# A change to a kernel

A Trainium2 kernel in raw Bass. Each change is traced through the code before it is run; then its result is given, and at the end why.

## The inputs

The reference program's inputs, by name, type and shape:

~~~text
x: float32 [3125, 256]
src: int32 [100000]
dst: int32 [100000]
edge_attr_32: float32 [100000, 32]
edge_type_3: int32 [100000]
L0_gnn_W_layer: float32 [256, 256]
L0_gnn_b_layer: float32 [256]
L0_gnn_w_a1: float32 [1, 256]
L0_gnn_b_a1: float32 [1]
L0_gnn_w_a2: float32 [1, 256]
L0_gnn_b_a2: float32 [1]
L0_ffn_attention_mask: float32 [8, 1, 1, 256]
L0_ffn_wr: float32 [256, 1]
L0_ffn_br: float32 [1]
L0_ffn_w1: float32 [256, 1024]
L0_ffn_b1: float32 [1024]
L0_ffn_w2: float32 [1024, 256]
L0_ffn_b2: float32 [256]
L1_gnn_weights: float32 [3, 3, 256, 256]
L1_gnn_roots: float32 [3, 256, 256]
L1_gnn_biases: float32 [3, 256]
L1_gnn_edge_w: float32 [32, 256]
L1_gnn_edge_b: float32 [256]
L1_ffn_Wr: float32 [256, 8]
L1_ffn_br: float32 [8]
L1_ffn_W1: float32 [8, 256, 512]
L1_ffn_b1: float32 [8, 512]
L1_ffn_W2: float32 [8, 512, 256]
L1_ffn_b2: float32 [8, 256]
L1_ffn_gamma: float32 [256]
L1_ffn_beta: float32 [256]
~~~

## The kernel

This version passes the check below. Parts that the changes do not touch are left out, as marked.

~~~python
import math
from contextlib import ExitStack
import concourse.bass as bass
from concourse import mybir
FP32 = mybir.dt.float32
BF16 = mybir.dt.bfloat16
FP16 = mybir.dt.float16
INT32 = mybir.dt.int32
ALU = mybir.AluOpType
ACT = mybir.ActivationFunctionType
X_AXIS = mybir.AxisListType.X
ds = bass.ds
P = 128
N = 3125
D = 256
NT = -(-N // P)
NP_ = NT * P
LAST = N - (NT - 1) * P
E = 100000
EP, EC = 125, 800
# ... lines 21 to 33 left out
XG = 4
# ... lines 35 to 41 left out
W_SRC, W_SEG = 32, 33
RW = 34
# ... lines 44 to 46 left out
def build(nc, t, out):
    ctx = ExitStack()
    with ctx:
# ... lines 50 to 52 left out
        def S(name):
            if name not in sems:
                sems[name] = ctx.enter_context(nc.semaphore(name))
            return sems[name]
# ... lines 57 to 62 left out
        def landed_before(l, h):
            return (64 * turns_G(h) if h < 5 else 0) + l * 64 * ((TB // 4 - h + XG - 1) // XG)
# ... lines 65 to 76 left out
            def did(self, ins):
                ins.then_inc(S(self.name), 1)
                self.n += 1
# ... lines 80 to 97 left out
        sort_mem = sb("sort_mem", [P, 7 * EC])
        keyA, keyB = (sort_mem[:EP, k * EC // 2:(k + 1) * EC // 2].bitcast(BF16) for k in range(2))
        dstm, segp = (sort_mem[:EP, (1 + k) * EC:(2 + k) * EC] for k in range(2))
        itemB = sort_mem[:EP, 3 * EC:5 * EC].rearrange("p (c e) -> p c e", c=2)
        tileA = sort_mem[:EP, 5 * EC:6 * EC]
        addrB = sort_mem[:, 6 * EC:7 * EC].bitcast(INT32)
        winpA, winpB = sb("winpA", [1, TA // 4], INT32), sb("winpB", [1, TB // 4], INT32)
# ... lines 105 to 120 left out
        raw = [acc_mem[:EP, k * EC:(k + 1) * EC].bitcast(INT32) for k in range(5)]
# ... lines 122 to 135 left out
        fill = acc_mem[:, o:o + 8 * RW]; o += 8 * RW
# ... lines 137 to 143 left out
        sent_at = acc_mem[:EP, o:o + SENT].bitcast(INT32); o += SENT
# ... lines 145 to 150 left out
        erec_mem = xnt_mem[:EP, o:o + 40 * RW]; o += 40 * RW
# ... lines 152 to 155 left out
        slot_i, row_i = (xnt_mem[:EP, o + k * 20:o + (k + 1) * 20].bitcast(INT32) for k in range(2)); o += 40
# ... lines 157 to 174 left out
        gidx = z(3136, 20, INT32).rearrange("p (h k) -> p h k", h=5)
# ... lines 176 to 186 left out
        stB = sort_mem[:, 0:80 * RW].rearrange("p (u c w) -> p u c w", u=4, c=20)
        stB_i = sort_mem[:, 80 * RW:80 * RW + 80].bitcast(INT32).rearrange("p (u c) -> p u c", u=4)
        assert 80 * RW + 80 <= 6 * EC
# ... lines 190 to 196 left out
        w_row = acc_mem[:, 0:NP_]
        o = NP_
# ... lines 199 to 201 left out
        seen = acc_mem[:, o:o + NP_ // 2].bitcast(BF16); o += NP_ // 2
        ycol = acc_mem[:, o:o + 2 * D].rearrange("p (h d) -> p h d", h=2); o += 2 * D
        assert o <= acc_end
        xt = xt_mem[:, 0:2 * NP_].rearrange("p (k n) -> p k n", k=2)
# ... lines 206 to 214 left out
        rec_mem = [x_mem[:, 16 * D + k * 4 * RW:16 * D + (k + 1) * 4 * RW] for k in range(TURN)]
        rec, reci = ([(m_ if dt == FP32 else m_.bitcast(dt)).rearrange("p (k w) -> p k w", k=4) for m_ in rec_mem]
                     for dt in (FP32, INT32))
# ... lines 218 to 227 left out
        winB = sort_mem[0:1, 16 * D:16 * D + TB].bitcast(INT32)
        winB4 = winB.rearrange("p (a b) -> p a b", b=4)
        xg = [m_[:, k * 4 * D:(k + 1) * 4 * D].rearrange("p (k d) -> p k d", k=4)
              for m_ in (sort_mem,) for k in range(XG)]
        ew = [x_mem[:, k * 4 * D:(k + 1) * 4 * D].rearrange("p (k d) -> p k d", k=4) for k in range(EW)]
        turned = sort_mem[:, 0:8 * D].rearrange("p (h n) -> p h n", h=2)
        flat = sort_mem[:, 8 * D:16 * D].rearrange("p (h m d) -> p h m d", h=2, m=4)
# ... lines 235 to 238 left out
        recB_d = dram("recB_d", [P * TB, RW])
        recA_d = dram("recA_d", [P * TA, 2])
        edge_d = dram("edge_d", [EP, EC * RW])
        h_d = dram("h_d", [NP_, HC])
        pay_d = dram("pay_d", [P, TA * HC])
        x_d = dram("x_d", [NP_, D])
        ew_d = dram("ew_d", [P, TB * D])
        x2_d = dram("x2_d", [NP_, D])
        tok_d = dram("tok_d", [1, NP_])
# ... lines 248 to 259 left out
        def _(sp):
# ... lines 261 to 278 left out
            for q in range(0, TB // 8, 27):
                n = min(27, TB // 8 - q)
                sp.dma_start(rows8[:, q:q + n, :], fill.rearrange("p (a c) -> p a c", a=1).broadcast_to([P, n, 8 * RW]))\
# ... lines 282 to 299 left out
            def stage_edges(n):
                for u in range(4):
# ... lines 302 to 305 left out
                    sp.dma_start(stB[:EP, u, :, :].rearrange("p c w -> p (c w)"),
                                 edge_d[:, ds(i * 20 * RW, 20 * RW)]).then_inc(S(f"fed{4 + u}"), 16)
# ... lines 308 to 324 left out
            for l in range(LAYERS):
# ... lines 326 to 332 left out
                if l == 0:
                    sp.wait_ge(S("edge_w_ready"), 1)
                    sp.wait_ge(S("x2_moved"), 16)
                def feed(Q):
                    h = Q % TURN
                    if Q >= TURN:
                        if l == 0:
                            sp.wait_ge(S("attr_packed"), Q - TURN + 1)
                        x_ = (Q - TURN) % XG
                        sp.wait_ge(S(f"landed{x_}"), landed_before(l, x_) + (Q - TURN) // XG * 64 + 64)
                        sp.wait_ge(S("seg_ready"), l * QB + Q - TURN + 1)
                    sp.dma_start(rec[h].rearrange("p k w -> p (k w)"),
                                 recs[:, Q * 4 * RW:(Q + 1) * 4 * RW]).then_inc(S(f"fed{h}"), 16)
                def store_ew(Q):
                    sp.wait_ge(S("ew_copied"), 2 * Q + 2)
                    sp.dma_start(ew_d[:, Q * 4 * D:(Q + 1) * 4 * D], ew[Q % EW].rearrange("p k d -> p (k d)"))\
                        .then_inc(S(f"ew_moved{Q % EW}"), 16)
                def load_ew(Q):
                    if Q < EW:
                        sp.wait_ge(S(f"ew_moved{Q}"), kept_before(l, Q))
                    sp.wait_ge(S("multiplied"), l * 2 * QB + max(0, 2 * Q - 2 * EW + 2))
                    sp.dma_start(ew[Q % EW].rearrange("p k d -> p (k d)"), ew_d[:, Q * 4 * D:(Q + 1) * 4 * D])\
                        .then_inc(S(f"ew_moved{Q % EW}"), 16)
                lag = LAG if l == 0 else EW
                for Q in range(QB + lag):
                    if Q < QB:
                        feed(Q)
                    if Q >= lag and l == 0:
                        store_ew(Q - lag)
                    elif Q >= lag:
                        load_ew(Q - lag)
            sp.wait_ge(S("multiplied"), LAYERS * 2 * QB)
            sp.wait_ge(S("seg_ready"), LAYERS * QB)
            sp.wait_ge(S("rec_turned"), QB)
            sp.dma_start(x_sb, x2_d.rearrange("(t p) d -> p t d", p=P)).then_inc(S("x2_moved"), 16)
            sp.wait_ge(S("x3_ready"), 1)
            sp.dma_start(wr_sb, t["L1_ffn_Wr"].rearrange("(k p) e -> p k e", p=P)).then_inc(S("gate_w_loaded"), 16)
            sp.dma_start(gate[0:1, 0:8], t["L1_ffn_br"].rearrange("(a e) -> a e", a=1)).then_inc(S("gate_w_loaded"), 16)
            for k, name in ((2, "L1_ffn_gamma"), (3, "L1_ffn_beta")):
                sp.dma_start(vecs[:, k, :], t[name].rearrange("(a d) -> a d", a=1).broadcast_to([P, D]))\
                    .then_inc(S("norm_w_loaded"), 16)
            sp.wait_ge(S("chosen"), 1)
            for c in range(2):
                e = sp.value_load(gate[0:1, 62 + c:63 + c].bitcast(INT32), min_val=0, max_val=NE - 1)
                sp.dma_start(w1_sb[:, :, c * FE:(c + 1) * FE],
                             t["L1_ffn_W1"][ds(e, 1), :, :].rearrange("e (k p) f -> p (e k) f", p=P)).then_inc(S("moe_w_loaded"), 16)
                sp.dma_start(w2_sb[:, 4 * c:4 * c + 4, :],
                             t["L1_ffn_W2"][ds(e, 1), :, :].rearrange("e (j p) d -> p (e j) d", p=P)).then_inc(S("moe_w_loaded"), 16)
                sp.dma_start(b1_sb[:, 4 * c:4 * c + 4],
                             t["b1_moe"][ds(e, 1), :, :].rearrange("e p j -> p (e j)")).then_inc(S("moe_w_loaded"), 16)
                sp.dma_start(vecs[:, c, :], t["L1_ffn_b2"][ds(e, 1), :].broadcast_to([P, D])).then_inc(S("moe_w_loaded"), 16)
            for t0 in range(0, NT, 5):
                sp.wait_ge(S("out_ready"), t0 // 5 + 1)
                if t0 + 5 < NT:
                    sp.dma_start(out[t0 * P:(t0 + 5) * P, :].rearrange("(t p) d -> p t d", p=P), x_sb[:, t0:t0 + 5, :])\
                        .then_inc(S("out_stored"), 16)
            sp.dma_start(out[(NT - 5) * P:(NT - 1) * P, :].rearrange("(t p) d -> p t d", p=P), x_sb[:, NT - 5:NT - 1, :])\
                .then_inc(S("out_stored"), 16)
            sp.dma_start(out[(NT - 1) * P:N, :], x_sb[0:LAST, NT - 1, :]).then_inc(S("out_stored"), 16)
            sp.wait_ge(S("out_stored"), 96)
            sp.wait_ge(S("x_loaded"), 32)
            sp.wait_ge(S("layer_w_loaded"), 16 * 13)
        @block.gpsimd
        def _(pool):
            g = nc.gpsimd
            g.memset(x_sb[:, NT - 1, :], 0.0).then_inc(S("x_zeroed"), 1)
            g.memset(fill, 0.0).then_inc(S("p_const"), 1)
            g.iota(iota, pattern=[[1, P]], base=0, channel_multiplier=0,
                   allow_small_or_imprecise_dtypes=True).then_inc(S("p_const"), 1)
            g.iota(iota_b, pattern=[[1, P]], base=0, channel_multiplier=0,
                   allow_small_or_imprecise_dtypes=True).then_inc(S("p_const"), 1)
            g.iota(iota_col, pattern=[[1, 1]], base=0, channel_multiplier=1,
                   allow_small_or_imprecise_dtypes=True).then_inc(S("p_const"), 1)
            g.iota(iotaT, pattern=[[1, TB]], base=0, channel_multiplier=0,
                   allow_small_or_imprecise_dtypes=True).then_inc(S("p_const"), 1)
            g.memset(ones, 1.0).then_inc(S("p_const"), 1)
            g.memset(ones_b, 1.0).then_inc(S("p_const"), 1)
            g.memset(zeros, 0.0).then_inc(S("p_const"), 1)
            g.memset(pick, 0.0).then_inc(S("p_const"), 1)
            g.memset(tri_b, 1.0).then_inc(S("p_const"), 1)
# ... lines 413 to 419 stand in the diff
            for c in range(SENT):
                u = c // 20 % 4
                if c >= 80 and c % 20 == 0:
                    pool.wait_ge(S(f"edges_put{u}"), c // 80 * 320)
                pool.indirect_dma_start(
                    out=recA_d, out_offset=bass.IndirectOffsetOnAxis(ap=sent_at[:, c:c + 1], axis=0),
                    in_=sent[:, c, :], in_offset=None).then_inc(S(f"edges_put{u}"), 16)
            def gather_h(i, quads=10):
                for j in range(quads):
                    h, turn, Q = j % 5, 2 * i + j // 5, 10 * i + j
                    if due(turn * 16):
                        pool.wait_ge(S(f"kept{h}"), turn * 16)
                    if due(Q - 4):
                        pool.wait_ge(S("a2_kept"), Q - 4)
                    pool.wait_ge(S("gidx_staged"), Q + 1)
                    pool.sem_inc(S("passed_pool"), 1)
                    for k in range(4):
                        pool.indirect_dma_start(
                            out=pay[:, h, k, :], out_offset=None, in_=h_d,
                            in_offset=bass.IndirectOffsetOnAxis(ap=gidx[:, h, k:k + 1], axis=0))\
                            .then_inc(S(f"landed{h}"), 16)
            pool.wait_ge(S("h_stored"), 16)
            looped(pool, TA // 40, gather_h)
            gather_h(TA // 40, TA // 4 % 10)
            def scatter_edges(n):
                for u in range(4):
                    pool.wait_ge(S(f"fed{4 + u}"), n * 32 + 32)
                    pool.sem_inc(S("passed_pool"), 1)
                    for k in range(20):
                        pool.indirect_dma_start(
                            out=recB_d, out_offset=bass.IndirectOffsetOnAxis(ap=stB_i[:EP, u, k:k + 1], axis=0),
                            in_=stB[:EP, u, k, :], in_offset=None).then_inc(S(f"edges_put{u}"), 16)
            looped(pool, BODIES // 4, scatter_edges)
            for l in range(LAYERS):
                if l == 0:
                    pool.wait_ge(S("x2_ready"), 1)
                    for u in range(4):
                        pool.wait_ge(S(f"edges_put{u}"), BODIES // 4 * 320 + SENT * 4)
                    g.memset(acc_mem, 0.0).then_inc(S("acc_zeroed"), 1)
                if l:
                    pool.wait_ge(S("flat_ready"), (l - 1) * NT + NT)
                    g.memset(acc_mem[:, 0:38 * AC], 0.0).then_inc(S("acc_zeroed"), 1)
                pool.wait_ge(S("state_stored"), l * 80 + 80)
                pool.wait_ge(S("x2_moved"), 16)
                def gather_x(i, quads=TURN):
                    for h in range(quads):
                        Q = TURN * i + h
                        pool.wait_ge(S(f"fed{h}"), fed_before(l, h) + i * 16 + 16)
                        if due(2 * Q - 2 * XG + 2):
                            pool.wait_ge(S("multiplied"), l * 2 * QB + 2 * Q - 2 * XG + 2)
                        pool.sem_inc(S("passed_pool"), 1)
# ... lines 471 to 477 stand in the diff
        @block.scalar
        def _(act):
            a = nc.scalar
            attr = t["edge_attr_32"].rearrange("(p e) f -> p (e f)", e=EC)
            def sqrt_of_var(n):
                if due(n):
                    act.wait_ge(S("var_ready"), n)
                a.activation(sd, sd, ACT.Sqrt).then_inc(S("std_ready"), 1)
            def load_attr(i, h):
                if due(i - 1):
                    act.wait_ge(S("attr_hi"), 3 * i - 3)
                    if not isinstance(i, int):
                        act.sem_inc(S("passed"), 1)
                act.dma_start(attr_in[:, h, :, :].rearrange("p c f -> p (c f)"),
                              attr[:, ds(i * 640, 640)]).then_inc(S(f"attr_loaded{h}"), 16)
            def store_base(s):
                nb = s["nb"]
                act.wait_ge(S("base_ready"), s["n"] + 1)
                for k in range(3):
                    act.dma_start(s["base_d"][k, :].rearrange("(k j b) -> j k b", j=100, b=nb),
                                  base_p[k][:100, :8 * nb].rearrange("j (k b) -> j k b", b=nb)).then_inc(S("base_stored"), 16)
                act.wait_ge(S("base_stored"), s["n"] * 48 + 48)
            def load_rows(i, h):
                if due(4 * i + 2 * h - 2):
                    act.wait_ge(S("ranked"), GROUPS_A + 4 * i + 2 * h - 2)
                rows = baseB_d[:, ds((2 * i + h) * 10 * BKT_B, 10 * BKT_B)].rearrange("s (k c) -> s k c", k=2)
                act.dma_start(kringL[EP:, 2 * h:2 * h + 2, :5 * BKT_B], rows).then_inc(S(f"row{h}"), 16)
            def make_records(i, h, n):
                act.wait_ge(S(f"attr_loaded{h}"), n * 16 + 16)
                if due(n):
                    act.wait_ge(S(f"edges_stored{h}"), n * 16)
                a.activation(erec[:, h, :, 0:F_ATTR], attr_in[:, h, :, :], ACT.Copy).then_inc(S("attr_hi"), 1)
                a.activation(erec[:, h, :, W_SRC].bitcast(INT32), itemB[:, 0, ds(i * 20, 20)].bitcast(INT32), ACT.Copy)\
                    .then_inc(S("attr_hi"), 1)
                a.activation(erec[:, h, :, W_SEG], itemB[:, 1, ds(i * 20, 20)], ACT.Copy).then_inc(S("attr_hi"), 1)
            def store_edges(i, h):
                act.wait_ge(S("attr_hi"), 3 * i + 3)
                if not isinstance(i, int):
                    act.sem_inc(S("passed"), 1)
                act.dma_start(edge_d[:, ds(i * 20 * RW, 20 * RW)],
                              erec[:, h, :, :].rearrange("p c w -> p (c w)")).then_inc(S(f"edges_stored{h}"), 16)
            act.wait_ge(S("p_const"), 12)
            store_base(SORT_B)
            store_base(SORT_A)
            act.dma_start(held[EP:, :], baseA_d).then_inc(S("held_rows"), 16)
            sqrt_of_var(1)
            def put_values(Q, h):
                act.wait_ge(S("lo_ready"), Q + 1)
                if due(4 * Q - 4):
                    act.wait_ge(S("column_put"), 4 * Q - 4)
                for k in range(4):
                    c = ds(4 * Q + k + SENT, 1)
                    a.activation(lput[:, h, k, 0, :], lone[:, h, k, :], ACT.Copy, scale=dstm[:, c]).then_inc(S("values_put"), 1)
                    a.activation(lput[:, h, k, 1, :], lone[:, h, k, :], ACT.Copy, scale=segp[:, c]).then_inc(S("values_put"), 1)
            def put_pair(i):
                for h in range(2):
                    put_values(2 * i + h, h)
            looped(act, PUT // 8, put_pair)
            def stage_quad(Q, h, turn):
                if due(Q - 4):
                    act.wait_ge(S("v_ready"), Q - 4)
                if due(turn * 64):
                    act.wait_ge(S(f"landed{h}"), turn * 64)
                act.sem_inc(S("passed"), 1)
                a.activation(gidx[:, h, :], recA[:, ds(Q * 4, 4), 0], ACT.Copy).then_inc(S("act_stepG"), 1)
                a.activation(gseg[:, h, :], recA[:, ds(Q * 4, 4), 1], ACT.Copy).then_inc(S("act_stepG"), 1)
                act.wait_ge(S("act_stepG"), Q * 2 + 2)
                act.sem_inc(S("passed"), 1)
                act.sem_inc(S("gidx_staged"), 1)
            def gather_side(n):
                for u in range(2):
                    i = 2 * n + u
                    first, last = isinstance(i, int) and i == 0, isinstance(i, int) and i == BODIES - 1
                    stage_quad(5 * i, 0, i)
                    if not first and not last:
                        load_attr(i + 1, 1 - u)
                    stage_quad(5 * i + 1, 1, i)
                    stage_quad(5 * i + 2, 2, i)
                    if not first:
                        for h in range(2):
# ... lines 558 to 616 left out
            def hidden(n, func):
# ... lines 618 to 629 left out
                chunk(6, 0, NP_ - 6 * 512)
# ... lines 631 to 647 left out
            act.dma_start(w_row, tok_d.broadcast_to([P, NP_])).then_inc(S("router_row"), 16)
# ... lines 649 to 730 left out
        def _(pe):
# ... lines 732 to 902 left out
            def two_products(n):
# ... lines 904 to 929 left out
                up(6, NP_ - 6 * 512)
                down(5, 1, 512)
                down(6, 0, NP_ - 6 * 512)
# ... lines 933 to 1027 left out
        def _(dve):
            v = nc.vector
            st = Steps(dve, "dve_step")
            dve.wait_ge(S("p_const"), 12)
# ... lines 1032 to 1039 left out
            st.did(v.tensor_copy(itemB[:, 0, :].bitcast(INT32), src_i))
# ... lines 1041 to 1051 left out
            def count(s):
# ... lines 1053 to 1078 left out
                ti = small[:nb, 2:3].bitcast(INT32)
                st.run(v.tensor_scalar(ti, cum[:nb, EC - 1:EC], 127.0, None, ALU.add))
                st.run(v.tensor_single_scalar(small[:nb, 3:4].bitcast(INT32), ti, 7, ALU.logical_shift_right))
                v.tensor_copy(small[:nb, 1:2], small[:nb, 3:4].bitcast(INT32)).then_inc(S("tiles_ready"), 1)
# ... lines 1083 to 1112 left out
                upper = winge[0:1, :T // 4].bitcast(INT32)
# ... lines 1114 to 1371 left out
                        flush_A(Q - 1, 1, wins)
                    if more:
                        logit_leak(Q + 1, (h + 1) % 2)
                    if more:
                        logit_less(Q + 1, (h + 1) % 2)
                    if not first:
                        flush_A(Q - 1, 2, wins)
                        flush_A(Q - 1, 3, wins)
            for q in range(3):
                onehot(q, q)
            logit(0, 0)
            looped(dve, TA // 16, attend)
            attend(TA // 16, TA // 4 % 4)
            wins = windows(TA // 4 - 1, winpA, BKT_A + 1)
            for k in range(4):
                flush_A(TA // 4 - 1, k, wins)
            dve.wait_ge(S("flushed"), TA)
            st.run(v.tensor_scalar(rs, acc[:, 0:NT, D], 0.0, None, ALU.is_equal))
            st.run(v.tensor_tensor(rs, rs, acc[:, 0:NT, D], ALU.add))
            st.run(v.reciprocal(rs, rs))
            for tt in range(NT):
                st.did(v.scalar_tensor_tensor(x_sb[:, tt, :], acc[:, tt, :D], rs[:, tt:tt + 1], x_sb[:, tt, :],
                                              ALU.mult, ALU.add))
            st.settle()
            dve.sem_inc(S("x1_ready"), 1)
            def token_tile(n, tt):
                dve.wait_ge(S("tok_done"), n * NT + tt + 1)
                y = ycol[:, tt % 2, :]
                v.tensor_tensor(y, bank[4 + tt % 4][:, :D], vecs[:, 1, :], ALU.add).then_inc(S("tok_added"), 1)
                dve.wait_ge(S("tok_added"), n * NT + tt + 1)
                return y
            layer_norm(2, xn, "xn2_ready", group=5)
            dve.wait_ge(S("mod_v_loaded"), 48)
            for t0 in range(0, NT, 5):
                st.run(v.tensor_tensor(dots, xn[:, t0:t0 + 5, :], vecs[:, 0:1, :].broadcast_to([P, 5, D]), ALU.mult))
                st.run(v.tensor_reduce(tok_w[:, t0:t0 + 5], dots, X_AXIS, ALU.add))
            st.did(v.tensor_scalar(real, iota_col, float(LAST), None, ALU.is_lt))
            st.did(v.tensor_scalar(low, iota, iota_col, None, ALU.is_lt))
            st.run(v.tensor_scalar(tok_w, tok_w, br_sb, None, ALU.add))
            st.run(v.tensor_scalar(tok_w[:, NT - 1:], tok_w[:, NT - 1:], real, None, ALU.mult))
            st.run(v.tensor_scalar(coef[:, 0:1], real, -1.0, 3.0e38, ALU.add, ALU.mult))
            st.run(v.tensor_tensor(tok_w[:, NT - 1:], tok_w[:, NT - 1:], coef[:, 0:1], ALU.add))
            dve.sem_inc(S("router_ready"), 1)
            dve.wait_ge(S("router_pe"), 1)
            st.run(v.tensor_copy(w_turn[:NT, :], bank[7][:NT, :P]))
            dve.sem_inc(S("router_turned"), 1)
            dve.wait_ge(S("router_row"), 16)
            st.run(v.memset(n_gt, 0.0))
            for tt in range(NT):
                w_ = tok_w[:, tt:tt + 1]
                for c, (lo_, n_, op) in enumerate(((0, tt * P, ALU.is_ge), (tt * P, NP_ - tt * P, ALU.is_gt))):
                    if n_:
                        st.run(v.scalar_tensor_tensor(seen[:, :n_], w_row[:, lo_:lo_ + n_], w_, ones[:, 0:1].broadcast_to([P, n_]),
                                                      op, ALU.mult, accum_out=n_gt[:, c, tt:tt + 1]))
                st.run(v.scalar_tensor_tensor(seen[:, :P], w_row[:, tt * P:(tt + 1) * P], w_, low, ALU.is_equal, ALU.mult,
                                              accum_out=n_gt[:, 2, tt:tt + 1]))
                cf = coef[:, tt:tt + 1]
                st.run(v.tensor_tensor(cf, n_gt[:, 0, tt:tt + 1], n_gt[:, 1, tt:tt + 1], ALU.add))
                st.run(v.tensor_tensor(cf, cf, n_gt[:, 2, tt:tt + 1], ALU.add))
                st.run(v.scalar_tensor_tensor(cf, cf, float(TOPK), w_, ALU.is_lt, ALU.mult))
                y = token_tile(0, tt)
                st.run(v.scalar_tensor_tensor(y, y, cf, xn[:, tt, :], ALU.mult, ALU.add))
                st.run(v.tensor_tensor(x_sb[:, tt, :], x_sb[:, tt, :], y, ALU.add))
                norm_stats(x_sb, tt)
            st.settle()
            dve.sem_inc(S("x2_ready"), 1)
            dve.wait_ge(S("edge_w_loaded"), 80)
            st.did(v.memset(one16, 1.0))
            st.run(v.tensor_copy(wb, be_f))
            st.run(v.tensor_tensor(be_r, be_f, wb, ALU.subtract))
            st.run(v.tensor_copy(be_p[0], be_r))
            st.run(v.tensor_tensor(be_p[1], be_r, be_p[0], ALU.subtract))
            row = small[:, 0:1].bitcast(INT32)
            st.run(v.tensor_copy(row, iota_col))
            st.run(v.tensor_single_scalar(row, row, 31, ALU.bitwise_and))
            st.run(v.tensor_copy(small[:, 1:2], row))
            for c in range(3):
                st.run(v.tensor_scalar(small[:, 2 + c:3 + c], small[:, 1:2], float(c), None, ALU.is_equal))
            st.run(v.tensor_scalar(wb, wb, small[:, 2:3], None, ALU.mult))
            for c in range(2):
                st.run(v.scalar_tensor_tensor(wb, be_p[c], small[:, 3 + c:4 + c], wb, ALU.mult, ALU.add))
            st.did(v.memset(msg[:, :, :, D:AC], 1.0))
            dve.wait_ge(S("acc_zeroed"), 1)
            for k in range(4):
                st.run(v.tensor_scalar(winB4[:, :, k], winpB, 7 * k, 127, ALU.logical_shift_right, ALU.bitwise_and))
            st.did(v.tensor_scalar(winB, winB, float(AC), None, ALU.mult))
            st.settle()
            dve.sem_inc(S("edge_w_ready"), 1)
            layer_norm(3, xn, "state_ready", stats_made=True, group=5)
            for l in range(LAYERS):
                if l:
                    dve.wait_ge(S("flat_ready"), (l - 1) * NT + NT)
                    st.did(v.memset(acc_mem[:, 38 * AC:], 0.0))
                    dve.wait_ge(S("acc_zeroed"), l + 1)
                    st.settle()
                def flush_B(Q, k, wins):
                    flush(Q, k, wins, bank[5 + (4 * Q + k) % 3], S("summed"), S("flushed_b"), l * TB)
                def compare(Q):
                    h = Q % TURN
                    dve.wait_ge(S(f"fed{h}"), fed_before(l, h) + Q // TURN * 16 + 16)
                    v.tensor_tensor(oneh[:, Q % 2, :, :], iota.rearrange("p (a s) -> p a s", a=1).broadcast_to([P, 4, P]),
                                    rec[h][:, :, W_SEG:W_SEG + 1].broadcast_to([P, 4, P]), ALU.is_equal)\
                        .then_inc(S("seg_ready"), 1)
                def multiply(Q, j):
                    h = Q % XG
                    if j == 0:
                        dve.wait_ge(S(f"landed{h}"), landed_before(l, h) + Q // XG * 64 + 64)
                        if Q > 1:
                            dve.wait_ge(S("summed"), l * TB + 4 * Q - 4)
                        if l == 0:
                            dve.wait_ge(S("ew_copied"), 2 * Q + 2)
                        else:
                            dve.wait_ge(S(f"ew_moved{h}"), kept_before(l, h) + Q // EW * 16 + 16)
                    v.tensor_tensor(msg[:, Q % 2, 2 * j:2 * j + 2, :D], ew[h][:, 2 * j:2 * j + 2, :],
                                    xg[h][:, 2 * j:2 * j + 2, :], ALU.mult).then_inc(S("multiplied"), 1)
                for Q in range(QB):
                    multiply(Q, 0)
                    multiply(Q, 1)
                    if Q:
                        wins = offsets(Q - 1)
                        flush_B(Q - 1, 0, wins)
                        flush_B(Q - 1, 1, wins)
                    compare(Q)
                    if Q:
                        flush_B(Q - 1, 2, wins)
                        flush_B(Q - 1, 3, wins)
                wins = offsets(QB - 1)
                for k in range(4):
                    flush_B(QB - 1, k, wins)
                dve.wait_ge(S("flushed_b"), l * TB + TB)
                if l == 0:
                    st.run(v.tensor_scalar(inv, acc[:, 0:BKT_B, D], 1.0, None, ALU.max))
                    st.run(v.reciprocal(inv, inv))
                dve.sem_inc(S("inv_ready"), 1)
                def copy_turned(tt, h):
                    if due(tt - 1):
                        dve.wait_ge(S("applied"), l * NT + tt - 1)
                    for b in range(2):
                        dve.wait_ge(S("flat_turned"), l * 2 * NT + 2 * tt + b + 1)
                        v.tensor_copy(turned[:, h, b * 512:(b + 1) * 512], bank[2 * h + b]).then_inc(S("turn_copied"), 1)
                def update(tt, h):
                    dve.wait_ge(S("applied"), l * NT + tt + 1)
                    xx = xn_mem[:, ds(tt * D, D)]
                    if due(tt):
                        dve.wait_ge(S("updated"), l * NT + tt)
                    v.tensor_tensor(biased, bank[4 + h][:, :D], vecs[:, l, :], ALU.add).then_inc(S("biased"), 1)
                    dve.wait_ge(S("biased"), l * NT + tt + 1)
                    v.scalar_tensor_tensor(xx, biased, 0.0, xx, ALU.max, ALU.add).then_inc(S("updated"), 1)
                def finish(tt):
                    if tt == 0:
                        dve.wait_ge(S("x2_moved"), 32)
                    dve.wait_ge(S("updated"), l * NT + tt + 1)
                    if tt == NT - 1:
                        st.run(v.tensor_scalar(xn[:, tt, :], xn[:, tt, :], real, None, ALU.mult))
                    st.run(v.tensor_tensor(x_sb[:, tt, :], x_sb[:, tt, :], xn[:, tt, :], ALU.add))
                    norm_stats(x_sb, tt)
                if l == LAYERS - 1:
                    copy_turned(0, 0)
                    for tt in range(NT):
                        if tt + 1 < NT:
                            copy_turned(tt + 1, (tt + 1) % 2)
                        update(tt, tt % 2)
                        if tt >= 6:
                            for done in range(min(tt, 2 * (tt - 6)), min(tt + 1, 2 * (tt - 5))):
                                finish(done)
                    continue
# ... lines 1538 to 1586 left out
            st.run(v.tensor_copy(G(62, 64).bitcast(INT32), G(50, 52)))
# ... lines 1588 to 1640 left out
~~~

## The check

Each version is built for the chip and then run in the instruction-level simulator with its race detector on. The run must end, and the outputs must be finite and agree with the reference within bounds. A version can fail by a data race, a semaphore race, a deadlock, NaN or inf, wrong values, a read of memory that it has not written, or a refusal by the build. The simulator fills memory that was never written with NaN and refuses most reads of bytes that still belong to an earlier tile. The race detector takes semaphore waits and drains, with what follows from them, as order. Queue order serves between TensorE's matmuls and transposes, except in the row-tile case below; on another engine it does not order a compute instruction's write after an earlier compute instruction's read, whatever the distance. It also counts as data races, when nothing orders them, two engines on one PSUM bank and 32-partition quadrant, reads included; two matmuls from different row tiles of one tiling mode into one bank and quadrant; and two Pool instructions in which different Q7 cores both read or both write the same 16 partitions, the cores being counted from each operand's start partition. A wait on an engine's compute instruction covers its earlier compute instructions. Most reads of SBUF or PSUM bytes last written under another tensor's name are refused, padding included.

## Change 1, to the kernel above

~~~diff
--- before.py
+++ after.py
@@ -413,7 +413,8 @@
             pool.wait_ge(S("p_const"), 10)
             g.memset(pick[:, 79:80], 1.0).then_inc(S("p_const"), 1)
             g.memset(fill.rearrange("p (t c) -> p t c", c=RW)[:, :, W_SEG:W_SEG + 1], -1.0).then_inc(S("p_const"), 1)
-            pool.wait_ge(S("p_const"), 12)
+            g.memset(fill.bitcast(INT32).rearrange("p (t c) -> p t c", c=RW)[:, :, W_SRC:W_SRC + 1], 2 * NP_).then_inc(S("p_const"), 1)
+            pool.wait_ge(S("p_const"), 13)
             pool.sem_inc(S("fill_ready"), 1)
             pool.wait_ge(S("sent_ready"), 1)
             pool.wait_ge(S("filled"), 16 * (1 + -(-(TB // 8) // 27)))
@@ -471,7 +472,8 @@
                         for k in range(4):
                             pool.indirect_dma_start(
                                 out=xg[h % XG][:, k, :], out_offset=None, in_=x_d,
-                                in_offset=bass.IndirectOffsetOnAxis(ap=reci[h][:, k, W_SRC:W_SRC + 1], axis=0))\
+                                in_offset=bass.IndirectOffsetOnAxis(ap=reci[h][:, k, W_SRC:W_SRC + 1], axis=0),
+                                bounds_check=NP_ - 1, oob_is_err=False)\
                                 .then_inc(S(f"landed{h % XG}"), 16)
                 looped(pool, TB // 4 // TURN, gather_x)
                 gather_x(TB // 4 // TURN, TB // 4 % TURN)
~~~

### Trace

1. Hunks.
 - Hunk 1 adds a Pool memset that writes int32 `2 * NP_` into word `W_SRC` (32) of each of the 8 records in `fill`. It increments `p_const` once more and raises the wait to 13.
 - Hunk 2 gives the `x_d` gather into `xg[h % XG]` the arguments `bounds_check=NP_ - 1, oob_is_err=False`. It touches `sort_mem`, `reci` and `landed0..3`.

2. Numbers: NT = 25 and NP_ = 3200, so the sentinel is 6400 and the bound is 3199. `fill` is `8*RW` = 272 columns, reshaped to 8 records of 34 words. The int32 view has the same width, and 6400 fits the dtype. The operand is SBUF on Pool, so it is legal.

3. Do the `p_const` counts still hold? The printed increments are fill, iota, iota_b, iota_col, iotaT, ones, ones_b, zeros, pick and tri_b, which is 10. Then come pick[79], `W_SEG` and `W_SRC`, giving 13. The zeroing of `fill` is covered by `pool.wait_ge(S("p_const"), 10)`. Words 32 and 33 are distinct bytes, so the two late memsets do not overlap. ACT and DVE still wait for 12. All increments come from Pool, and a wait on one of its instructions covers earlier ones, so 12 still names the `W_SEG` memset. `fill_ready` follows the wait for 13, so the SP copies are ordered behind the new write. This closes.

4. Who reads the new word? SP copies `fill` into `rows8`, which presumably views `recB_d`; that line is left out. `scatter_edges` then overwrites rows with real edges. Unclaimed slots keep source 6400 and segment -1.0. Could `recA_d` be filled from the same words and send 6400 into the unbounded `h_d` gather? That fill is left out. ACT reads columns 0 and 1 through one view, and column 1 holds a segment. If that view is float, int32 6400 is a subnormal that converts to 0. No failure can be shown there.

5. What does the bounded gather do for a padding row? Index 6400 > 3199 and the error is suppressed, so that partition's 256 values in `xg[h % XG][:, k, :]` are not written. Formerly index 0 fetched a finite row. The semaphore still gets its increment, so `landed` keeps its count and no hang follows.

6. What is in those bytes at the first trip? Slots 0..3 are `sort_mem[:, k*4*D:(k+1)*4*D]`, columns 0 to 4095 on all 128 partitions, with no memset before Q = 0. The printed prior users are `keyA`, `keyB`, `dstm`, `segp`, `itemB` (all `[:EP]`) and the stage ring, loaded as `stB[:EP, u, :, :]`. EP is 125, so these write partitions 0..124 only. `addrB` is full height but starts at 6*EC = 4800. `winB` is partition 0 from column 4096. Partitions 125..127 of columns 0..4095 have no printed writer before the gather. `turned` and `flat` are written later, after the layer 0 aggregation.

7. Does a padding row reach partitions 125..127 in the first four quads? Tiles are counted per bucket as (count + 127) >> 7, so a bucket's last tile is partly empty. Its empty slots would be at high partitions if rank is the partition; the address computation is left out. `acc_mem` is cleared in parts `0:38*AC` and `38*AC:`, so there are more than 38 buckets' worth of columns. That suggests fewer than about 2630 edges each, under 21 tiles; with 75 buckets it would be about 11. A bucket end within the first 16 tiles is then likely.

8. Is such a row read? Yes: `multiply` takes the whole `xg[h][:, 2*j:2*j+2, :]` on 128 partitions into `msg`. NaN times `ew` stays NaN. The one-hot row for segment -1.0 is all zeros, but a matmul sums 0 * NaN = NaN over the contraction, so the entire bucket's accumulator is poisoned. The zero one-hot does not mask it.

9. Middle trip: at Q = 20, slot 0 holds rows from earlier gathers, so a skipped row leaves finite stale x, and zero times finite is harmless. In layer 1 the slots start with finite `turned`/`flat` data. The WAR wait on `multiplied` still precedes every gather from Q = 4 on in each layer. Only the first use of each slot is exposed. Below partition 125, old stage records stay readable, being the same tensor; int32 indices seen as fp32 are tiny finite values.

10. Weighing: the constants, semaphores and ordering hold. The likely fault is the first pass over each `xg` slot, where skipped partitions 125..127 keep the simulator's NaN and carry it through `multiplied` into the sums. A left-out full-height writer of `sort_mem` would be the escape. The forecast is NaN on the way.

Verdict before the run: it produces NaN or inf (chance of passing: 24 in 100).

### Result

The version produced NaN or inf.

~~~text
NonfiniteError: sort_mem has 768 nan elements, 1.171875%
~~~

## Trying a fix

Step 6 named this fault, with step 8: the 1.171875% gives 65536 elements, `multiply`'s read of 128 partitions by `2*D` columns. The 768 NaNs equal 3 * 256, one skipped `k` row on partitions 125..127. The repair must give all first-use `xg` bytes finite data.

~~~diff
--- before.py
+++ after.py
@@ -463,4 +463,7 @@
                 pool.wait_ge(S("state_stored"), l * 80 + 80)
                 pool.wait_ge(S("x2_moved"), 16)
+                if l == 0:
+                    g.memset(sort_mem[:, 0:16 * D], 0.0).then_inc(S("p_const"), 1)
+                    pool.wait_ge(S("p_const"), 14)
                 def gather_x(i, quads=TURN):
                     for h in range(quads):
~~~

The memset covers all four `xg` slots, columns 0 to 4095, and the wait for 14 puts it before the first gather. It follows `edges_put`, `x2_ready` and `state_stored`, so it adds little ordering risk beyond the gathers' own. `winB` starts at column 4096 and stays clear. The `p_const` waits for 12 and 13 keep their meaning. Left-out users of `sort_mem` or of the padding index remain the main doubt. Chance of passing: 85 in 100.

The patched version passed the check.

The pass bears out that unwritten rows of the `xg` slots were the fault; the patched version was not run on a chip. The patch cures it and keeps the sentinel and the bounds check. The gathers of layer 0 now also wait for a Pool memset of 4096 columns. The message gives a count that fits three rows; that they were partitions 125 to 127 of one `k` is inferred from the code, not reported.

## Why change 1 failed

A gather that skips an out-of-bounds row still counts in `landed`, so the semaphore shows that the gather ended, not that each row was written. Before the change a padding row was fetched like any other, and that protected the partitions which earlier users of `sort_mem` left alone. The deciding rule, NaN in unwritten memory, is the check's. On a chip those partitions hold leftovers: finite ones whose products with `ew` stay finite would do no harm, NaN or infinity would spoil the sums.

The trace in hindsight. The forecast was right. Step 6 decided it, by finding no printed writer for partitions 125 to 127 of columns 0 to 4095; step 8 carried the NaN to `multiply`.

Step 9 is false in "Only the first use of each slot is exposed": a location stays unwritten until its first in-bounds row, so skips on successive turns keep it exposed. The memset in the patched version covers those later turns too. Step 6 leaves `tileA` out of its list of printed users: its columns 4000 to 4799 overlap the last slot, but it too is `[:EP]`, so the conclusion stands.

Step 7 guessed that ranks fill low partitions first, and step 4 rested on the left-out `rows8` and `recA_d` lines. The runs settle that padding reached unwritten partitions and that the escape of step 10, a left-out full-height writer of `sort_mem`, did not cover them. The accumulator poisoning of step 8 was not reached by the message.

To carry over. When a gather gains a bounds check that silently skips rows, check that the bytes which a skipped row leaves as they were, on every partition and column, have been written before they are read; a zero one-hot row does not mask NaN. Compare the height of each earlier writer, here 125, with the 128 partitions that are read.
